# A change to a kernel

A Trainium2 kernel in raw Bass. Each change is traced through the code before it is run; then its result is given, and at the end why.

## The inputs

From the reference program:

~~~python
kernel_name = 'mk_audio_tower_d4_tok_audfeat256_r4_b3e719'
~~~

The reference program's inputs, by name, type and shape:

~~~text
x: float32 [16, 250, 64]
L0_tok_W_qry: float32 [64, 64]
L0_tok_W_key: float32 [64, 64]
L0_tok_v: float32 [64]
L0_tok_b: float32 [64]
L0_attn_Wq: float32 [64, 64]
L0_attn_bq: float32 [64]
L0_attn_Wk: float32 [64, 64]
L0_attn_bk: float32 [64]
L0_attn_Wv: float32 [64, 64]
L0_attn_bv: float32 [64]
L0_ffn_attention_mask: float32 [8, 1, 1, 1024]
L0_ffn_wr: float32 [64, 1]
L0_ffn_br: float32 [1]
L0_ffn_w1: float32 [64, 256]
L0_ffn_b1: float32 [256]
L0_ffn_w2: float32 [256, 64]
L0_ffn_b2: float32 [64]
L1_attn_Wqkv: float32 [192, 64]
L1_attn_bqkv: float32 [192]
L1_attn_Wproj: float32 [64, 64]
L1_attn_bproj: float32 [64]
L1_attn_temperature: float32 [1, 8, 1, 1]
L1_ffn_Wr: float32 [64, 64]
L1_ffn_br: float32 [64]
L1_ffn_W1: float32 [64, 64, 128]
L1_ffn_b1: float32 [64, 128]
L1_ffn_W2: float32 [64, 128, 64]
L1_ffn_b2: float32 [64, 64]
L2_attn_W_Q: float32 [64, 64]
L2_attn_W_K: float32 [64, 64]
L2_attn_W_V: float32 [64, 64]
L2_ffn_Wr: float32 [64, 8]
L2_ffn_br: float32 [8]
L2_ffn_W1: float32 [8, 64, 64]
L2_ffn_b1: float32 [8, 64]
L2_ffn_g1: float32 [8, 64]
L2_ffn_be1: float32 [8, 64]
L2_ffn_m1: float32 [8, 64]
L2_ffn_v1: float32 [8, 64]
L2_ffn_W2: float32 [8, 64, 64]
L2_ffn_b2: float32 [8, 64]
L2_ffn_g2: float32 [8, 64]
L2_ffn_be2: float32 [8, 64]
L2_ffn_m2: float32 [8, 64]
L2_ffn_v2: float32 [8, 64]
L2_ffn_Wo: float32 [8, 64, 64]
L2_ffn_bo: float32 [8, 64]
L3_attn_ln_gamma: float32 [64]
L3_attn_ln_beta: float32 [64]
L3_attn_Wq: float32 [64, 64]
L3_attn_bq: float32 [64]
L3_attn_Wk: float32 [64, 64]
L3_attn_bk: float32 [64]
L3_attn_Wv: float32 [64, 64]
L3_attn_bv: float32 [64]
L3_attn_Wpos: float32 [64, 64]
L3_attn_bpos: float32 [64]
L3_attn_Wo: float32 [64, 64]
L3_attn_bo: float32 [64]
L3_attn_u_bias: float32 [1, 4, 1, 16]
L3_attn_v_bias: float32 [1, 4, 1, 16]
L3_ffn_W1: float32 [64, 256]
L3_ffn_b1: float32 [256]
L3_ffn_Wg: float32 [256, 8]
L3_ffn_bg: float32 [8]
L3_ffn_Wd: float32 [8, 256, 64]
L3_ffn_bd: float32 [8, 64]
~~~

## The kernel

This version passes the check below. Parts that the changes do not touch are left out, as marked.

~~~python
from contextlib import ExitStack
import numpy as np
import concourse.bass as bass
from concourse import mybir
F32 = mybir.dt.float32
I32 = mybir.dt.int32
U32 = mybir.dt.uint32
BF16 = mybir.dt.bfloat16
ALU = mybir.AluOpType
ACT = mybir.ActivationFunctionType
AX = mybir.AxisListType
SEQS, FRAMES, FEAT, WINDOW = 16, 250, 64, 9
POS = FRAMES - WINDOW + 1
PAIRS = SEQS // 2
COLS = PAIRS * POS
TILE = POS // 2
TILES = 2 * PAIRS
# ... lines 18 to 24 left out
def tile(j):
    return slice(j * TILE, (j + 1) * TILE)
# ... lines 27 to 81 left out
def layer_norm(nc, name, h, x, w, ps):
    with Stage(nc, name) as s:
# ... lines 84 to 90 left out
        with nc.Block() as block:
# ... lines 92 to 115 left out
            def _(dve):
# ... lines 117 to 120 left out
                dve.reciprocal(rstd[:], std[:]).then_inc(rstd_ready, 1)
# ... lines 122 to 125 left out
def window_attention(nc, x_dram, h, w, ps):
    with Stage(nc, "win") as s:
        frames = s.sb("frames", [128, PAIRS, FRAMES])
        query = s.sb("query", [128, PAIRS, POS])
        key = s.sb("key", [128, PAIRS, FRAMES])
# ... lines 131 to 134 left out
        total = s.sb("total", [TILE, TILES * 2])
# ... lines 136 to 140 left out
        turned, top_ready, less_top, exp_ready = s.sem("turned"), s.sem("top_ready"), s.sem("less_top"), s.sem("exp_ready")
        total_ready, inverse_ready, weight_ready = s.sem("total_ready"), s.sem("inverse_ready"), s.sem("weight_ready")
        rows_turned, rows_kept = s.sem("rows_turned"), s.sem("rows_kept")
        spread_ready, product_ready, added = s.sem("spread_ready"), s.sem("product_ready"), s.sem("added")
        with nc.Block() as block:
# ... lines 146 to 185 left out
            def _(act):
# ... lines 187 to 197 left out
                act.activation(token[:], token[:], ACT.Exp).then_inc(exp_ready, 1)
# ... lines 199 to 202 left out
            def _(dve):
                for c in range(CHUNKS):
                    dve.wait_ge(key_ready, c + 1)
                    dve.tensor_copy(key[:, 2 * c:2 * c + 2, :], ps[4 + c][:, :2 * FRAMES].rearrange("p (b n) -> p b n", b=2)).then_inc(key_kept, 1)
                dve.wait_ge(key_kept, CHUNKS)
                dve.wait_ge(query_kept, CHUNKS)
                for o in range(WINDOW):
                    dve.tensor_tensor(hidden[:, o], query[:], key[:, :, o:o + POS], ALU.add).then_inc(sum_ready, 1)
# ... lines 211 to 215 left out
                dve.wait_ge(exp_ready, 1)
                dve.tensor_reduce(total[:], token[:], AX.X, ALU.add).then_inc(total_ready, 1)
                dve.wait_ge(total_ready, 1)
                dve.reciprocal(top[:], total[:]).then_inc(inverse_ready, 1)
                dve.wait_ge(inverse_ready, 1)
# ... lines 221 to 239 left out
def batch_axis_attention(nc, h, x, w, ps):
    blocks, hd = 8, 8
    with Stage(nc, "mix") as s:
        pos_major = {n: s.sb(n + "_pos", [TILE, 2, blocks, SEQS, hd]) for n in ("query", "key", "value")}
        entry_major = {n: s.sb(n + "_entry", [128, COLS]) for n in ("query", "key", "value")}
        row_major = {n: s.sb(n + "_row", [TILE, TILES, 128]) for n in ("key", "value")}
        mixed = s.sb("mixed", [TILE, 2, SEQS, blocks, hd])
        top = s.sb("top", [TILE, 2 * blocks])
        total = s.sb("total", [TILE, 2 * blocks])
        inverse = s.sb("inverse", [TILE, 2 * blocks])
# ... lines 250 to 264 left out
        mixed_ready, mixed_kept, back_ready, h_ready = (s.sem(n) for n in ("mixed_ready", "mixed_kept", "back_ready", "h_ready"))
# ... lines 266 to 268 left out
        with nc.Block() as block:
            @block.tensor
            def _(pe):
# ... lines 272 to 287 left out
                turn("key", 0, key_entry_ready)
# ... lines 289 to 292 left out
                turn_rows("key", 0, key_row_ready)
# ... lines 294 to 296 left out
                for n in range(2):
                    pe.wait_ge(key_row_kept, 4)
                    for k in range(4):
                        for t in range(2):
                            i = 2 * (4 * n + k) + t
                            mm = pe.matmul(ps[n][:, 128 * k:128 * k + 128], row_major["key"][:, i], row_major["value"][:, i],
# ... lines 303 to 313 left out
                pe.wait_ge(mixed_kept, 4)
# ... lines 315 to 321 left out
            def _(act):
                for b in range(4):
                    act.wait_ge(key_entry_ready, b + 1)
                    act.activation(entries("key", b), ps[b][:, :CHUNK].rearrange("p (k c) -> p k c", k=4), ACT.Copy).then_inc(key_entry_kept, 1)
# ... lines 326 to 329 left out
                for g in range(blocks):
                    rows_ = entry_major["key"][:, g * POS:(g + 1) * POS]
                    act.activation(rows_, rows_, ACT.Exp, bias=key_top[:, g:g + 1], accum_out=key_total[:, g:g + 1]).then_inc(key_exp, 1)
                for b in range(4):
                    act.wait_ge(key_row_ready, b + 1)
                    act.activation(row_major["key"][:, 4 * b:4 * b + 4, :], ps[b][0:TILE, :].rearrange("p (k e) -> p k e", k=4), ACT.Copy).then_inc(key_row_kept, 1)
# ... lines 336 to 342 left out
            def _(dve):
                for j in range(TILES):
                    dve.wait_ge(qkv_ready, j + 1)
                    for i, n in enumerate(("query", "key", "value")):
# ... lines 347 to 355 left out
                dve.tensor_reduce(key_top[:], entry_major["key"][:].rearrange("p (g n) -> p g n", n=POS), AX.X, ALU.max, negate=True).then_inc(key_top_ready, 1)
# ... lines 357 to 360 left out
                dve.tensor_reduce(total[:], wide, AX.X, ALU.add).then_inc(q_total, 1)
                dve.wait_ge(q_total, 1)
                dve.reciprocal(inverse[:], total[:]).then_inc(q_inverse, 1)
                dve.wait_ge(q_inverse, 1)
                dve.tensor_scalar(top[:], inverse[:], float(SEQS * hd) ** 0.5, None, ALU.mult).then_inc(q_inverse, 1)
                dve.wait_ge(key_exp, blocks)
                dve.reciprocal(key_inverse[:], key_total[:]).then_inc(key_inverse_ready, 1)
                dve.wait_ge(key_inverse_ready, 1)
                for g in range(blocks):
                    rows_ = entry_major["key"][:, g * POS:(g + 1) * POS]
# ... lines 371 to 376 left out
                for t in range(2):
                    for n in range(2):
                        dve.wait_ge(mixed_ready, 2 * t + n + 1)
                        dst = mixed[:, t, :, 4 * n:4 * n + 4].rearrange("p r h j -> p h r j")
                        dve.tensor_copy(dst, ps[4 + 2 * t + n][0:TILE, :].rearrange("p (h r j) -> p h r j", h=4, r=SEQS)).then_inc(mixed_kept, 1)
# ... lines 382 to 478 left out
def taylor_attention(nc, h, x, w, ps):
    heads, hd, feats, group = 8, 8, 45, 8
# ... lines 481 to 483 left out
    with Stage(nc, "tay") as s:
# ... lines 485 to 493 left out
        inverse = s.sb("inverse", [TILE, 2, 4 * heads])
# ... lines 495 to 514 left out
        with nc.Block() as block:
# ... lines 516 to 588 left out
            def _(dve):
# ... lines 590 to 598 left out
                dve.reciprocal(norm2[:], norm[:]).then_inc(norm_inverse, 1)
# ... lines 600 to 612 left out
                for p in range(PAIRS):
                    dve.wait_ge(y_ready, 4 * p + 4)
                    got = ps[p % 4][0:TILE, 0:288].rearrange("p (n e) -> p n e", e=hd + 1)
                    dve.reciprocal(inverse[:, p % 2].unsqueeze(2), got[:, :, 0:1]).then_inc(y_inverse, 1)
                    dve.wait_ge(y_inverse, p + 1)
                    dve.tensor_tensor(y[:, 2 * p:2 * p + 2].rearrange("p j a h e -> p (j a h) e"), got[:, :, 1:],
                                      inverse[:, p % 2].unsqueeze(2).to_broadcast([TILE, 4 * heads, hd]), ALU.mult).then_inc(y_kept, 1)
# ... lines 620 to 640 left out
def expert_routing(nc, x, w, ps, r):
    cols = 2 * TILES
    tokens = r["tokens"]
    with Stage(nc, "route") as s:
# ... lines 645 to 654 left out
        before = s.sb("before", [TILE, EXPERTS, cols], BF16)
# ... lines 656 to 683 left out
        with nc.Block() as block:
            @block.tensor
            def _(pe):
# ... lines 687 to 704 left out
                for half in range(2):
                    for d in range(2):
                        pe.wait_ge(hot_tiles, 4 * half + 3 + d)
                        for k in range(cols):
                            mm = pe.matmul(ps[5 + d][:, 0:128], lane_hot[:, k], (tile_high if d == 0 else tile_hot)[:, k],
                                           start=(half + k == 0), stop=(half == 1 and k == cols - 1))
# ... lines 711 to 734 left out
            def _(dve):
# ... lines 736 to 755 left out
                dve.reciprocal(r["gates"][:, 0], denominator[:]).then_inc(gates_ready, 1)
# ... lines 757 to 801 left out
                for half in range(2):
                    mine = slice(cols * half, cols * half + cols)
                    if half:
# ... lines 805 to 807 left out
                    dve.wait_ge(hot_tiles, 4 * half + 2)
                    dve.tensor_scalar(tile_high[:], tile_hot, w["moe_high"][0:TILE, :], None, ALU.mult).then_inc(hot_tiles, 1)
                    dve.wait_ge(hot_tiles, 4 * half + 3)
# ... lines 811 to 911 left out
def expert_sum(nc, h, w, ps, r):
    cols = 2 * TILES
    with Stage(nc, "sum") as s:
        rows_in = s.sb("rows_in", [TILE, cols, 2, FEAT])
        total = s.sb("total", [TILE, cols, FEAT])
        gathered = [s.sem(f"gathered{c}") for c in range(CHUNKS)]
        scaled, total_ready, out_ready, h_ready = s.sem("scaled"), s.sem("total_ready"), s.sem("out_ready"), s.sem("h_ready")
        with nc.Block() as block:
# ... lines 920 to 927 left out
            def _(dve):
                for c in range(CHUNKS):
# ... lines 930 to 934 left out
                    dve.tensor_tensor(total[:, mine], rows_in[:, mine, 0], rows_in[:, mine, 1], ALU.add).then_inc(total_ready, 1)
# ... lines 936 to 939 left out
            def _(pe):
                for c in range(CHUNKS):
                    pe.matmul(ps[c][:, :CHUNK], w["moe_b2"], r["combine_t"][:, chunk(c)], start=True, stop=False, skip_group_check=True)
                for c in range(CHUNKS):
                    pe.wait_ge(total_ready, c + 1)
                    for k in range(4):
                        j = 4 * c + k
                        mm = pe.matmul(ps[c][:, tile(k)], total[:, 2 * j:2 * j + 2].rearrange("p a f -> p (a f)"), w["ident"][0:TILE, 0:TILE],
# ... lines 948 to 968 left out
def retention(nc, h, x, w, ps):
    wide = POS + TILE
    with Stage(nc, "ret") as s:
        query = s.sb("query", [128, COLS])
        key = s.sb("key", [128, COLS])
# ... lines 974 to 978 left out
        with nc.Block() as block:
            @block.tensor
            def _(pe):
# ... lines 982 to 994 left out
                def scores(q):
# ... lines 996 to 998 left out
                    half = slice(64 * a, 64 * a + 64)
                    at = POS * p
                    pe.matmul(ps[4 + q % 4][0:TILE, 0:POS], key[half, tile(2 * p)], query[half, at:at + POS], start=True, stop=True)
                    pe.matmul(ps[4 + q % 4][0:TILE, POS:wide], key[half, tile(2 * p + 1)], query[half, at + TILE:at + POS], start=True, stop=True).then_inc(score_ready, 1)
# ... lines 1003 to 1020 left out
            def _(dve):
                for i, dst in enumerate((query, key)):
# ... lines 1023 to 1040 left out
            def _(pool):
                for i, dst in enumerate((query, key)):
# ... lines 1043 to 1045 left out
def soft_mixture(nc, h, x, w, ps):
    experts = 8
    with Stage(nc, "mixture") as s:
# ... lines 1049 to 1052 left out
        total = s.sb("total", [TILE, 2])
        inverse = s.sb("inverse", [TILE, 2])
# ... lines 1055 to 1061 left out
        (feat_ready, logits_ready, gate_steps, exp_ready, gate_spread, gate_kept, gate_turned, gate_t_kept, bias_ready, bias_kept,
         root_ready, scale_steps, up_ready, up_kept, mid_ready, mid_kept, gated, out_ready, h_ready) = (s.sem(n) for n in (
             "feat_ready logits_ready gate_steps exp_ready gate_spread gate_kept gate_turned gate_t_kept bias_ready bias_kept "
# ... lines 1065 to 1069 left out
        with nc.Block() as block:
# ... lines 1071 to 1109 left out
            def _(act):
# ... lines 1111 to 1113 left out
                act.activation(gate_tmp[:], gate_tmp[:], ACT.Exp).then_inc(exp_ready, 1)
# ... lines 1115 to 1140 left out
            def _(dve):
                dve.tensor_reduce(feat[:], x[:].rearrange("q (p n) -> q n p", n=POS), AX.X, ALU.add).then_inc(feat_ready, 1)
                dve.wait_ge(root_ready, 2)
                dve.reciprocal(scale[:], root[:]).then_inc(scale_steps, 1)
# ... lines 1145 to 1160 left out
                dve.wait_ge(exp_ready, 1)
                dve.tensor_reduce(total[:], gate_tmp[:], AX.X, ALU.add).then_inc(gate_steps, 1)
                dve.wait_ge(gate_steps, 4)
                dve.reciprocal(inverse[:], total[:]).then_inc(gate_steps, 1)
                dve.wait_ge(gate_steps, 5)
                dve.tensor_tensor(gate[:], gate_tmp[:], inverse[:].unsqueeze(2).to_broadcast([TILE, 2, experts]), ALU.mult).then_inc(gate_steps, 1)
# ... lines 1167 to 1179 left out
def relative_attention(nc, h, x, w, ps):
    heads, hd, reach, near = 4, 16, 30, TILE + 29
    first_near = [0, POS - near]
    with Stage(nc, "rel") as s:
        xg = s.sb("xg", [128, COLS])
        query_u = s.sb("query_u", [128, heads, COLS])
        query_v = s.sb("query_v", [128, COLS])
        key = s.sb("key", [128, COLS])
        value = s.sb("value", [TILE, TILES, 128])
        turn_a = s.sb("turn_a", [128, heads, COLS])
# ... lines 1190 to 1197 left out
        near_b = [s.sb(f"near{t}", [TILE, 2, heads, POS]) for t in range(2)]
        scores = s.sb("scores", [TILE, 2, heads, POS])
        top = s.sb("top", [TILE, 2, heads])
        total = s.sb("total", [TILE, 2, heads])
        inverse = s.sb("inverse", [TILE, 2, heads])
# ... lines 1203 to 1209 left out
        (dot_ready, near_ready, near_kept, far_added, score_kept, top_ready, exp_ready, prob_turned, prob_kept, mixed_ready,
         inverse_ready, mixed_kept, back_ready, back_kept, out_ready, h_ready) = (s.sem(n) for n in (
             "dot_ready near_ready near_kept far_added score_kept top_ready exp_ready prob_turned prob_kept mixed_ready "
             "inverse_ready mixed_kept back_ready back_kept out_ready h_ready").split())
        with nc.Block() as block:
            @block.tensor
            def _(pe):
# ... lines 1217 to 1220 left out
                for c in range(CHUNKS):
                    if c == 3:
                        pe.wait_ge(edge_steps, 1)
                    pe.matmul(ps[4 + c][:, :CHUNK], w["rel_k"], xg[:, chunk(c)], start=True, stop=True).then_inc(k_ready, 1)
                for b in range(4):
                    pe.wait_ge(k_kept, b + 1)
                    for k in range(4):
                        mm = pe.matmul(ps[4 + b][0:TILE, 128 * k:128 * k + 128], xg[:, tile(4 * b + k)], w["rel_v"], start=True, stop=True)
                    mm.then_inc(v_ready, 1)
                pe.wait_ge(q_kept, 5 * CHUNKS)
                pe.wait_ge(edge_steps, 5)
                for j in range(TILES):
                    mm = pe.matmul(ps[0][0:TILE, 24 * j:24 * j + 24], query_v[:, tile(j)], edge_wide[:].rearrange("p i e -> p (i e)"), start=True, stop=True)
                mm.then_inc(edge_ready, 1)
                pe.wait_ge(v_kept, 4)
                for n in range(heads * CHUNKS):
                    hh, c = n // CHUNKS, n % CHUNKS
                    if n >= 3:
                        pe.wait_ge(turn_scaled, 2 * (n - 3) + 2)
                    pe.matmul(ps[1 + 2 * (n % 3)][:, :CHUNK], w["rel_pos"][:, 128 * hh:128 * hh + 128], query_v[:, chunk(c)], start=True, stop=True)
                    pe.matmul(ps[2 + 2 * (n % 3)][:, :CHUNK], w["rel_pos_s"][:, 128 * hh:128 * hh + 128], query_v[:, chunk(c)], start=True, stop=True).then_inc(turn_ready, 1)
            @block.scalar
            def _(act):
                for c in range(CHUNKS):
                    act.activation(xg[:, chunk(c)], x[:, chunk(c)], ACT.Identity, scale=w["rel_gamma"], bias=w["rel_beta"]).then_inc(x_ready, 1)
                act.wait_ge(biases, 3)
                for c in range(CHUNKS):
                    act.wait_ge(q_ready, c + 1)
                    for hh in range(heads):
                        act.activation(query_u[:, hh, chunk(c)], ps[c][:, :CHUNK], ACT.Identity, scale=w["rel_head"][:, hh:hh + 1], bias=bias_u[:, hh:hh + 1]).then_inc(q_kept, 1)
                    act.activation(query_v[:, chunk(c)], ps[c][:, :CHUNK], ACT.Identity, scale=float(hd) ** -0.5, bias=bias_v[:]).then_inc(q_kept, 1)
            @block.vector
            def _(dve):
                dve.tensor_scalar(bias_u[:], w["rel_head"], w["rel_qu"][:, 0:1], None, ALU.mult).then_inc(biases, 1)
                dve.wait_ge(biases, 1)
                dve.scalar_tensor_tensor(bias_u[:], w["rel_head"], w["rel_qu"][:, 1:2], bias_u[:], ALU.mult, ALU.add).then_inc(biases, 1)
                dve.tensor_scalar(bias_v[:], w["rel_qu"][:, 0:1], w["rel_qu"][:, 2:3], float(hd) ** -0.5, ALU.add, ALU.mult).then_inc(biases, 1)
                dve.wait_ge(edge_w_ready, 1)
                dve.tensor_tensor(edge_w[:, 0:2], ps[7][:, 0:2], w["rel_posb"].to_broadcast([128, 2]), ALU.add).then_inc(edge_steps, 1)
                dve.tensor_copy(edge_w[:, 2:3], w["rel_posb"]).then_inc(edge_steps, 1)
                dve.wait_ge(edge_steps, 2)
                for i in range(3):
                    dve.tensor_scalar(edge_wide[:, i], w["rel_head8"], edge_w[:, i:i + 1], None, ALU.mult).then_inc(edge_steps, 1)
                for c in range(CHUNKS):
                    dve.wait_ge(k_ready, c + 1)
                    dve.tensor_scalar(key[:, chunk(c)], ps[4 + c][:, :CHUNK], w["rel_kb"], None, ALU.add).then_inc(k_kept, 1)
                for b in range(4):
                    dve.wait_ge(v_ready, b + 1)
                    dve.tensor_tensor(value[:, 4 * b:4 * b + 4], ps[4 + b][0:TILE, :].rearrange("p (k f) -> p k f", k=4),
                                      w["rel_vb"][0:TILE, :].unsqueeze(1).to_broadcast([TILE, 4, 128]), ALU.add).then_inc(v_kept, 1)
                dve.wait_ge(edge_ready, 1)
                dve.tensor_copy(edge[:].rearrange("p j i e -> p (j i e)"), ps[0][0:TILE, 0:24 * TILES]).then_inc(edge_kept, 1)
                dve.wait_ge(edge_kept, 1)
                dve.tensor_tensor(right[:], edge[:, :, 1], edge[:, :, 0], ALU.subtract).then_inc(edge_done, 1)
                dve.tensor_tensor(shift[:], edge[:, :, 0], edge[:, :, 2], ALU.subtract).then_inc(edge_done, 1)
                for n in range(heads * CHUNKS):
                    hh, c = n // CHUNKS, n % CHUNKS
                    dve.wait_ge(turn_ready, n + 1)
                    if n >= 2:
                        dve.wait_ge(turned, n - 1)
                    for k in range(2):
                        table = w["rel_t"][:, POS * k:POS * k + POS].unsqueeze(1).to_broadcast([128, 2, POS])
                        out = turn_a[:, hh, chunk(c)] if k == 0 else turn_b[:, n % 2]
                        dve.tensor_tensor(out.rearrange("p (b n) -> p b n", b=2), ps[1 + k + 2 * (n % 3)][:, :CHUNK].rearrange("p (b n) -> p b n", b=2),
                                          table, ALU.mult).then_inc(turn_scaled, 1)
                dve.wait_ge(edge_done, 2)
            @block.gpsimd
            def _(pool):
                for t in range(2):
                    pool.memset(near_b[t][:], 0.0).then_inc(zeroed, 1)
                for n in range(heads * CHUNKS):
                    hh, c = n // CHUNKS, n % CHUNKS
                    pool.wait_ge(turn_scaled, 2 * n + 2)
                    pool.tensor_tensor(turn_a[:, hh, chunk(c)], turn_a[:, hh, chunk(c)], turn_b[:, n % 2], ALU.add).then_inc(turned, 1)
                pool.wait_ge(zeroed, 2)
        units = 2 * SEQS
        unit = [(u // 4, u % 2, (u // 2) % 2) for u in range(units)]
        with nc.Block() as block:
            @block.tensor
            def _(pe):
# ... lines 1301 to 1317 stand in the diff
                            pe.wait_ge(prob_kept, 2 * (u - 1) + b + 1)
                        for k in range(4):
                            if k % 2 == 0:
                                pe.wait_ge(exp_ready, heads * u + 2 * b + k // 2 + 1)
                            mm = pe.transpose(ps[4 + b][0:TILE, tile(k)], scores[:, u % 2, 2 * b + k // 2, tile(k % 2)], w["ident"][0:TILE, 0:TILE])
                        mm.then_inc(prob_turned, 1)
                def mix(u):
                    p, a, t = unit[u]
                    if u >= 2:
                        pe.wait_ge(mixed_kept, u - 1)
                    for hh in range(heads):
                        pe.wait_ge(prob_kept, 2 * u + hh // 2 + 1)
                        for k in range(2):
                            mm = pe.matmul(ps[6 + u % 2][0:TILE, hd * hh:hd * hh + hd], probs_t[:, u % 2, hh // 2, tile(2 * (hh % 2) + k)],
                                           value[:, 2 * p + k, 64 * a + hd * hh:64 * a + hd * hh + hd], start=(k == 0), stop=(k == 1))
                    mm.then_inc(mixed_ready, 1)
                for n in range(units + 2):
                    if n < units:
                        dots(n)
                    if 1 <= n <= units:
                        turn_probs(n - 1)
                    if n >= 2:
                        mix(n - 2)
                pe.wait_ge(mixed_kept, units)
                for j in range(TILES):
                    mm = pe.transpose(ps[j // 4][:, tile(j % 4)], mixed[:, j].rearrange("p a h e -> p (a h e)"), w["ident"][0:TILE, 0:TILE])
                    if j % 4 == 3:
                        mm.then_inc(back_ready, 1)
                for c in range(CHUNKS):
                    pe.wait_ge(back_kept, c + 1)
                    pe.matmul(ps[4 + c][:, :CHUNK], w["rel_o"], mixed_f[:, chunk(c)], start=True, stop=True).then_inc(out_ready, 1)
            @block.scalar
# ... lines 1350 to 1355 stand in the diff
                def keep_probs(u):
                    for b in range(2):
                        act.wait_ge(prob_turned, 2 * u + b + 1)
                        if u >= 2 and b == 0:
                            act.wait_ge(mixed_ready, u - 1)
                        act.activation(probs_t[:, u % 2, b], ps[4 + b][0:TILE, :CHUNK], ACT.Copy).then_inc(prob_kept, 1)
                for n in range(units + 1):
                    if n < units:
                        exps(n)
                    if n >= 1:
                        keep_probs(n - 1)
                for c in range(CHUNKS):
                    act.wait_ge(back_ready, c + 1)
                    act.activation(mixed_f[:, chunk(c)], ps[c][:, :CHUNK], ACT.Copy).then_inc(back_kept, 1)
            @block.vector
            def _(dve):
# ... lines 1372 to 1388 stand in the diff
                    dve.wait_ge(far_added, heads * (u + 1))
                    dve.tensor_tensor(scores[:, u % 2], scores[:, u % 2], near_b[t][:, (u // 4) % 2], ALU.add).then_inc(score_kept, 1)
                    dve.wait_ge(score_kept, u + 1)
# ... lines 1392 to 1410 stand in the diff
                dve.wait_ge(h_ready, CHUNKS)
def best_expert_ffn(nc, h, x, w, ps, out_dram):
    experts, blocks = 8, 2
    cols = 2 * TILES
    with Stage(nc, "top1") as s:
        hidden = s.sb("hidden", [128, blocks, 2, COLS])
        prob = s.sb("prob", [TILE, cols, experts])
        part = s.sb("part", [TILE, cols, experts])
        best = s.sb("best", [TILE, cols])
        total = s.sb("total", [TILE, cols])
        inverse = s.sb("inverse", [TILE, cols])
        gate_t = s.sb("gate_t", [experts, cols, TILE])
        scaled = s.sb("scaled", [TILE, 4, experts, FEAT])
        summed = s.sb("summed", [TILE, 2, FEAT])
        final = s.sb("final", [TILE, cols, FEAT])
        (up_ready, up_kept, logits_ready, steps, exp_ready, gate_turned, gate_kept, y_ready, y_scaled, rest_ready, y_summed,
         final_ready, stored) = (s.sem(n) for n in (
             "up_ready up_kept logits_ready steps exp_ready gate_turned gate_kept y_ready y_scaled rest_ready y_summed final_ready stored").split())
        with nc.Block() as block:
            @block.tensor
            def _(pe):
                for n in range(16):
                    c, m, a = n // 4, (n // 2) % 2, n % 2
                    if n >= 8:
                        pe.wait_ge(up_kept, n - 7)
                    half = slice(64 * a, 64 * a + 64)
                    pe.matmul(ps[n % 8][:, :CHUNK], w["top_1"][half, 128 * m:128 * m + 128], x[half, chunk(c)], start=True, stop=True).then_inc(up_ready, 1)
                pe.wait_ge(up_kept, 16)
                for col in range(cols):
                    j, a = col // 2, col % 2
                    for m in range(blocks):
                        mm = pe.matmul(ps[0][0:TILE, 8 * col:8 * col + 8], hidden[:, m, a, tile(j)], w["top_g"][:, 8 * m:8 * m + 8], start=(m == 0), stop=(m == 1))
                mm.then_inc(logits_ready, 1)
                def experts_of(n):
                    if n >= 4:
                        pe.wait_ge(y_scaled, n - 3)
                    for m in range(blocks):
                        mm = pe.matmul(ps[4 + n % 4][0:TILE, :], hidden[:, m, n % 2, tile(n // 2)], w["top_d"][:, 512 * m:512 * m + 512], start=(m == 0), stop=(m == 1))
                    mm.then_inc(y_ready, 1)
                for n in range(4):
                    experts_of(n)
                pe.wait_ge(steps, 10)
                for b in range(8):
                    if b >= 4:
                        pe.wait_ge(gate_kept, b - 3)
                    for k in range(4):
                        mm = pe.transpose(ps[b % 4][0:experts, tile(k)], prob[:, 4 * b + k], w["ident"][0:TILE, 0:TILE])
                    mm.then_inc(gate_turned, 1)
                pe.wait_ge(gate_kept, 8)
                for n in range(cols):
                    if n >= 4:
                        experts_of(n)
                        pe.wait_ge(final_ready, n - 3)
                    pe.matmul(ps[n % 4][0:TILE, 0:FEAT], gate_t[:, n], w["top_bd"][0:experts, :], start=True, stop=False)
                    pe.matmul(ps[n % 4][0:TILE, 0:FEAT], h[:, tile(n // 2)], w["ident"][:, 64 * (n % 2):64 * (n % 2) + 64], start=False, stop=True).then_inc(rest_ready, 1)
            @block.scalar
            def _(act):
                for n in range(16):
                    c, m, a = n // 4, (n // 2) % 2, n % 2
                    act.wait_ge(up_ready, n + 1)
                    act.activation(hidden[:, m, a, chunk(c)], ps[n % 8][:, :CHUNK], ACT.Gelu, bias=w["top_b1"][:, m:m + 1]).then_inc(up_kept, 1)
                act.wait_ge(steps, 3)
                act.activation(prob[:], prob[:], ACT.Exp).then_inc(exp_ready, 1)
                for b in range(8):
                    act.wait_ge(gate_turned, b + 1)
                    act.activation(gate_t[:, 4 * b:4 * b + 4], ps[b % 4][0:experts, :CHUNK].rearrange("p (k n) -> p k n", k=4), ACT.Copy).then_inc(gate_kept, 1)
            @block.vector
            def _(dve):
                wide = [TILE, cols, experts]
                dve.wait_ge(logits_ready, 1)
                dve.tensor_tensor(prob[:], ps[0][0:TILE, 0:8 * cols].rearrange("p (a e) -> p a e", e=experts), w["top_bg"][0:TILE, :].unsqueeze(1).to_broadcast(wide), ALU.add).then_inc(steps, 1)
                dve.wait_ge(steps, 1)
                dve.tensor_reduce(best[:], prob[:], AX.X, ALU.max).then_inc(steps, 1)
                dve.wait_ge(steps, 2)
                dve.tensor_tensor(prob[:], prob[:], best[:].unsqueeze(2).to_broadcast(wide), ALU.subtract).then_inc(steps, 1)
                dve.wait_ge(exp_ready, 1)
                dve.tensor_reduce(total[:], prob[:], AX.X, ALU.add).then_inc(steps, 1)
                dve.wait_ge(steps, 4)
                dve.reciprocal(inverse[:], total[:]).then_inc(steps, 1)
                dve.wait_ge(steps, 5)
                dve.tensor_tensor(prob[:], prob[:], inverse[:].unsqueeze(2).to_broadcast(wide), ALU.mult).then_inc(steps, 1)
# ... lines 1492 to 1498 left out
                dve.tensor_reduce(best[:], part[:], AX.X, ALU.min).then_inc(exp_ready, 1)
                dve.wait_ge(exp_ready, 2)
                dve.tensor_tensor(part[:], w["top_iota"][0:TILE, :].unsqueeze(1).to_broadcast(wide), best[:].unsqueeze(2).to_broadcast(wide), ALU.is_equal).then_inc(exp_ready, 1)
                dve.wait_ge(exp_ready, 3)
# ... lines 1503 to 1537 left out
def parts(i):
# ... lines 1539 to 1542 left out
    half = np.arange(128) // 64
# ... lines 1544 to 1557 left out
    add(0, "mean", (half[:, None] == half[None, :]) / 64.0)
# ... lines 1559 to 1658 left out
    add(7, "rel_s", both(es))
# ... lines 1660 to 1671 left out
def pack(i):
    where, blocks, at, groups = {}, [], 0, {}
    for group, name, a in sorted(parts(i), key=lambda p: p[0]):
# ... lines 1675 to 1692 left out
        ps = [ctx.enter_context(nc.psum_tensor(f"bank{b}", [128, 512], F32)) for b in range(8)]
# ... lines 1694 to 1736 left out
~~~

## The check

Each version is built for the chip and then run in the instruction-level simulator with its race detector on. The run must end, and the outputs must be finite and agree with the reference within bounds. A version can fail by a data race, a semaphore race, a deadlock, NaN or inf, wrong values, a read of memory that it has not written, or a refusal by the build. The simulator fills memory that was never written with NaN and refuses most reads of bytes that still belong to an earlier tile. The race detector takes semaphore waits and drains, with what follows from them, as order. Queue order serves between TensorE's matmuls and transposes, except in the row-tile case below; on another engine it does not order a compute instruction's write after an earlier compute instruction's read, whatever the distance. It also counts as data races, when nothing orders them, two engines on one PSUM bank and 32-partition quadrant, reads included; two matmuls from different row tiles of one tiling mode into one bank and quadrant; and two Pool instructions in which different Q7 cores both read or both write the same 16 partitions, the cores being counted from each operand's start partition. A wait on an engine's compute instruction covers its earlier compute instructions. Most reads of SBUF or PSUM bytes last written under another tensor's name are refused, padding included.

## Change 1, to the kernel above

~~~diff
--- before.py
+++ after.py
@@ -1301,17 +1301,16 @@
                 def dots(u):
                     p, a, t = unit[u]
                     half = slice(64 * a, 64 * a + 64)
-                    if u:
-                        pe.wait_ge(near_kept, heads * u)
-                        pe.wait_ge(far_added, heads * u)
                     for hh in range(heads):
-                        mm = pe.matmul(ps[2 + hh // 2][0:TILE, near * (hh % 2):near * (hh % 2) + near], turn_a[half, hh, tile(2 * p + t)],
-                                       w["rel_s"][half, first_near[t]:first_near[t] + near], start=True, stop=True)
-                    mm.then_inc(near_ready, 1)
+                        if u and hh % 2 == 0:
+                            pe.wait_ge(near_kept, heads * (u - 1) + hh + 2)
+                        pe.matmul(ps[2 + hh // 2][0:TILE, near * (hh % 2):near * (hh % 2) + near], turn_a[half, hh, tile(2 * p + t)],
+                                  w["rel_s"][half, first_near[t]:first_near[t] + near], start=True, stop=True).then_inc(near_ready, 1)
                     for hh in range(heads):
-                        mm = pe.matmul(ps[hh // 2][0:TILE, POS * (hh % 2):POS * (hh % 2) + POS], query_u[half, hh, tile(2 * p + t)],
-                                       key[half, POS * p:POS * p + POS], start=True, stop=True)
-                    mm.then_inc(dot_ready, 1)
+                        if u and hh % 2 == 0:
+                            pe.wait_ge(far_added, heads * (u - 1) + hh + 2)
+                        pe.matmul(ps[hh // 2][0:TILE, POS * (hh % 2):POS * (hh % 2) + POS], query_u[half, hh, tile(2 * p + t)],
+                                  key[half, POS * p:POS * p + POS], start=True, stop=True).then_inc(dot_ready, 1)
                 def turn_probs(u):
                     for b in range(2):
                         if u:
@@ -1350,6 +1349,8 @@
             def _(act):
                 def exps(u):
                     act.wait_ge(top_ready, 2 * u + 2)
+                    if u >= 2:
+                        act.wait_ge(inverse_ready, u - 1)
                     for hh in range(heads):
                         row = scores[:, u % 2, hh]
                         act.activation(row, row, ACT.Exp, bias=top[:, u % 2, hh:hh + 1], accum_out=total[:, u % 2, hh:hh + 1]).then_inc(exp_ready, 1)
@@ -1372,17 +1373,19 @@
                 def keep_scores(u):
                     p, a, t = unit[u]
                     j, at = 2 * p + t, first_near[t]
-                    dve.wait_ge(near_ready, u + 1)
                     if u >= 4:
                         dve.wait_ge(score_kept, u - 3)
                     for hh in range(heads):
+                        if hh % 2 == 0:
+                            dve.wait_ge(near_ready, heads * u + hh + 2)
                         dve.scalar_tensor_tensor(near_b[t][:, (u // 4) % 2, hh, at:at + near], ps[2 + hh // 2][0:TILE, near * (hh % 2):near * (hh % 2) + near],
                                                  shift[:, j, 4 * a + hh:4 * a + hh + 1], w["rel_near"][0:TILE, near * t:near * t + near],
                                                  ALU.subtract, ALU.mult).then_inc(near_kept, 1)
-                    dve.wait_ge(dot_ready, u + 1)
                     if u >= 2:
                         dve.wait_ge(prob_turned, 2 * (u - 1))
                     for hh in range(heads):
+                        if hh % 2 == 0:
+                            dve.wait_ge(dot_ready, heads * u + hh + 2)
                         dve.scalar_tensor_tensor(scores[:, u % 2, hh], w["rel_right"][0:TILE, POS * t:POS * t + POS], right[:, j, 4 * a + hh:4 * a + hh + 1],
                                                  ps[hh // 2][0:TILE, POS * (hh % 2):POS * (hh % 2) + POS], ALU.mult, ALU.add).then_inc(far_added, 1)
                     dve.wait_ge(near_kept, heads * (u + 1))
@@ -1392,19 +1395,24 @@
                     if u >= 2:
                         dve.wait_ge(exp_ready, heads * (u - 1))
                     dve.tensor_reduce(top[:, u % 2], scores[:, u % 2], AX.X, ALU.max, negate=True).then_inc(top_ready, 2)
+                def invert(u):
+                    dve.wait_ge(exp_ready, heads * (u + 1))
+                    if u >= 2:
+                        dve.wait_ge(mixed_kept, u - 1)
+                    dve.reciprocal(inverse[:, u % 2], total[:, u % 2]).then_inc(inverse_ready, 1)
                 def keep_mixed(u):
                     p, a, t = unit[u]
-                    dve.wait_ge(exp_ready, heads * (u + 1))
-                    dve.reciprocal(inverse[:, u % 2], total[:, u % 2]).then_inc(inverse_ready, 1)
                     dve.wait_ge(inverse_ready, u + 1)
                     dve.wait_ge(mixed_ready, u + 1)
                     dve.tensor_tensor(mixed[:, 2 * p + t, a], ps[6 + u % 2][0:TILE, 0:64].rearrange("p (h e) -> p h e", h=heads),
                                       inverse[:, u % 2].unsqueeze(2).to_broadcast([TILE, heads, hd]), ALU.mult).then_inc(mixed_kept, 1)
                 for n in range(units + 2):
                     if n >= 2:
-                        keep_mixed(n - 2)
+                        invert(n - 2)
                     if n < units:
                         keep_scores(n)
+                    if n >= 2:
+                        keep_mixed(n - 2)
                 for c in range(CHUNKS):
                     dve.wait_ge(out_ready, c + 1)
                     dve.scalar_tensor_tensor(h[:, chunk(c)], ps[4 + c][:, :CHUNK], w["rel_ob"], h[:, chunk(c)], ALU.add, ALU.add).then_inc(h_ready, 1)
~~~

### Trace

1. The diff, hunk by hunk.
 - `dots(u)`: the joint waits on `near_kept` and `far_added` at `heads * u` become one wait per bank pair. `near_ready` and `dot_ready` now rise once per matmul. Banks 2 and 3 (near) and 0 and 1 (dot).
 - `exps(u)`: a new wait on `inverse_ready` at `u - 1` when `u >= 2`; it concerns `total`.
 - `keep_scores(u)`: the waits on `near_ready` and `dot_ready` move into the head loops, at `heads * u + hh + 2` for even `hh`.
 - The reciprocal moves to `invert(u)`, with a new `mixed_kept` wait. The loop order becomes invert, keep_scores, keep_mixed.

2. Near producer against consumer. Four increments per unit give 4u+1 to 4u+4. For u=0, DVE waits for 2 at hh=0 and 4 at hh=2. For u=17 it waits for 70 and 72; for u=31, 126 and 128. `ps[2 + hh // 2]` puts heads 0,1 in bank 2 and heads 2,3 in bank 3, so 4u+2 means both writers of bank 2 are done and 4u+4 both writers of bank 3. Could DVE read bank 2 while head 1 is being written? The threshold is hh+2 rather than hh+1, so no. Bank 3 may still be written meanwhile, but that is another bank. The Trainium skill says matmuls start and complete in program order, so the counts name definite matmuls. Columns reach 300 (near = 150), and 484 for the dots, inside 512.

3. Reuse of near banks. `pe.wait_ge(near_kept, heads * (u - 1) + hh + 2)` gives 2 and 4 at u=1, 66 and 68 at u=17, 122 and 124 at u=31. `near_kept` rises once per head in head order, so 4(u-1)+2 means DVE has read both halves of bank 2 for u-1, and 4u those of bank 3. The dot side has the same arithmetic: DVE waits 4u+2, 4u+4 on `dot_ready`, and PE waits 4(u-1)+2, 4u on `far_added` for banks 0 and 1.

4. Row tiles. `half` starts at 64a and a = u % 2, so neighbouring units use different row tiles into the same bank. Without the joint wait, can unit u's bank 2 matmul meet unit u-1's? The chain is: matmuls of u-1 in bank 2, `near_ready` 4(u-1)+2, DVE reads, `near_kept` 4(u-1)+2, matmul of u. Each bank has its own such chain, so the two row tiles are ordered in every shared bank. Within one unit all matmuls use one row tile. The two matmuls in a bank both use `start=True`; the second clears bits, not data, as the Trainium skill's PSUM page states, and nothing accumulates afterwards.

5. `near_b` and `scores`. Units u and u+1 with a=0,1 share `near_b[t][:, (u//4)%2]`. Does the write of u+1 follow the read of u? `keep_scores(u)` has `dve.wait_ge(score_kept, u + 1)` after the add that reads it, so DVE has already waited. The `scores[:, u % 2]` writes come after `dve.wait_ge(prob_turned, 2 * (u - 1))`, which is unit u-2's second transpose group; that follows its exps and, through `top_ready`, its max reduction. The near writes of u still precede the add through `near_kept` at 4(u+1).

6. `total`. Act writes `total[:, u % 2]` in `exps(u)`, and the reader of the old value is the reciprocal of u-2. Formerly `keep_mixed(u-2)` with its waits stood before `keep_scores(u)`. Now `act.wait_ge(inverse_ready, u - 1)` covers it: reciprocals 0 to u-2 are u-1 increments (1 at u=2, 30 at u=31). `invert(u)` reads only after `exp_ready` reaches 4(u+1), all four accumulator outputs.

7. `inverse`. `invert(u)` overwrites the slot last read by `keep_mixed(u-2)`; the wait `mixed_kept` at u-1 is met exactly by multiplications 0 to u-2. At u=2 that is 1, at u=31 it is 30. `keep_mixed(u)` waits `inverse_ready` at u+1 before reading, so same-engine read after write has its semaphore. At n, only `invert` up to n-2 has been issued, so a later reciprocal cannot overwrite early.

8. `top`. The max of u waits `exp_ready` at 4(u-1), the exps of u-2; this slot is safe and unchanged.

9. Deadlock, by round n.
 - DVE `invert(n-2)` needs `exps(n-2)`, which needs `keep_scores(n-2)` and `invert(n-4)`; both are issued earlier. Its `mixed_kept` n-3 comes from `keep_mixed(n-4)`, in round n-2.
 - `keep_scores(n)` needs `dots(n)` and `turn_probs(n-2)`. `dots(n)` needs `keep_scores(n-1)`, and on the PE queue lies behind `mix(n-3)`, which needs `keep_probs(n-3)` and `keep_mixed(n-5)`. `keep_probs(n-3)` follows `exps(n-2)` on Act. All are earlier.
 - `keep_mixed(n-2)` needs `mix(n-2)`, behind `dots(n)` and `turn_probs(n-1)`. The latter needs `exps(n-1)`, whose `inverse_ready` n-2 comes from `invert(n-3)` in round n-1, and `keep_probs(n-2)`, which Act issues after `exps(n-1)` but which needs only `turn_probs(n-2)` and `mix(n-4)`.
 - `exps(n)` needs `keep_scores(n)` and `invert(n-2)`, both of which DVE reaches before `keep_mixed(n-2)`.
 First rounds: n=0 and 1 have no inverts. At n=2 `invert(0)` needs `exp_ready` 4 from `exps(0)`, which waits only on `top_ready` 2. Last rounds: n=32 and 33 run invert and keep_mixed for 30 and 31, with `turn_probs(31)` at n=32 fed by `exps(31)`. No cycle appears.

10. `mix` banks 6 and 7. `mixed_kept` u-1 covers the read of u-2 in `ps[6 + u % 2]`, although that read now comes after `keep_scores`. `probs_t` reuse waits `mixed_ready` u-1. Both counts hold.

11. Tail. `pe.wait_ge(mixed_kept, units)` is the last DVE multiplication; it covers the DVE reads of banks 0 to 3 before the final transposes. `out` writes banks 4 to 7 after `back_kept`, behind Act's last `keep_probs`.

12. Semaphores and legality. `near_ready` and `dot_ready` rise only on PE, and `inverse_ready` and `mixed_kept` only on DVE, so thresholds name unique increments. No operand or allocation is new.

13. Weighing. No fault was found on the printed lines. The riskiest new access is the PE write into bank 2 or 0 for unit u while DVE still works on the pair's other bank, across row tiles. It is closed by `pe.wait_ge(near_kept, heads * (u - 1) + hh + 2)` and its `far_added` twin. `total` is closed by the added `inverse_ready` wait. The forecast is a pass.

Verdict before the run: it passes the check (chance of passing: 94 in 100).

### Result

The version passed the check.

## Why change 1 passed

A near version failed with a data race:

~~~text
RaceCondition: Single-core race (core 0)
WRITE(rel_total) without proper synchronization with prior op READ(rel_total) which is DVE instruction #694, but this WRITE is only synchronized with DVE instructions through #693.
Prior Instruction I-7584 : DVE Reciprocal wait:S[rel_exp_ready]>=4 out=[dt.float32@rel_inverse_set:[[8, 121], [1, 4]]] in=[dt.float32@rel_total_set:[[8, 121], [1, 4]]]  update:S[rel_inverse_ready]++1
[cut]
~~~

From that version to this one:

~~~diff
--- before.py
+++ after.py
@@ -1350,4 +1350,6 @@
                 def exps(u):
                     act.wait_ge(top_ready, 2 * u + 2)
+                    if u >= 2:
+                        act.wait_ge(inverse_ready, u - 1)
                     for hh in range(heads):
                         row = scores[:, u % 2, hh]
@@ -1394,8 +1396,11 @@
                         dve.wait_ge(exp_ready, heads * (u - 1))
                     dve.tensor_reduce(top[:, u % 2], scores[:, u % 2], AX.X, ALU.max, negate=True).then_inc(top_ready, 2)
+                def invert(u):
+                    dve.wait_ge(exp_ready, heads * (u + 1))
+                    if u >= 2:
+                        dve.wait_ge(mixed_kept, u - 1)
+                    dve.reciprocal(inverse[:, u % 2], total[:, u % 2]).then_inc(inverse_ready, 1)
                 def keep_mixed(u):
                     p, a, t = unit[u]
-                    dve.wait_ge(exp_ready, heads * (u + 1))
-                    dve.reciprocal(inverse[:, u % 2], total[:, u % 2]).then_inc(inverse_ready, 1)
                     dve.wait_ge(inverse_ready, u + 1)
                     dve.wait_ge(mixed_ready, u + 1)
@@ -1403,4 +1408,6 @@
                                       inverse[:, u % 2].unsqueeze(2).to_broadcast([TILE, heads, hd]), ALU.mult).then_inc(mixed_kept, 1)
                 for n in range(units + 2):
+                    if n >= 2:
+                        invert(n - 2)
                     if n < units:
                         keep_scores(n)
~~~

The weak place is `total[:, u % 2]`: `exps(u)` overwrites it through `accum_out`, while the reciprocal of unit u-2 reads it. In the starting kernel `keep_mixed(n - 2)`, reciprocal included, stood before `keep_scores(n)`, so `act.wait_ge(top_ready, 2 * u + 2)` covered that read as an earlier DVE instruction.

The near version kept the reciprocal inside `keep_mixed`, with no `keep_mixed(n - 2)` before `keep_scores(n)`. Its message names a WRITE of `rel_total` against DVE Reciprocal #694, waiting `rel_exp_ready` >= 4, so u=0. The write was synchronized only through #693. The writer is likely `exps(2)`; #693 is likely the max reduction of unit 2.

Here `invert(n - 2)` stands before `keep_scores(n)`, so `top_ready` covers the reciprocal again, and `act.wait_ge(inverse_ready, u - 1)` names it directly: 1 at u=2, 30 at u=31. By the check's rule that a wait covers earlier instructions, either closes this pair; each alone was not run in this version's arrangement.

Splitting `invert` from the late multiplication leaves `inverse[:, u % 2]` to guard: `dve.wait_ge(mixed_kept, u - 1)` holds the overwrite behind the multiplication of u-2. It is not the only order there: `keep_mixed(u - 1)` waits `inverse_ready` at u, a reciprocal issued after that multiplication, so by the covering rule that wait reaches it too. The rule is the check's: on DVE, queue order does not order a write after an earlier read.

On a chip. No chip run of this version is shown, and a pass in the simulator leaves that open.

The trace in hindsight. The forecast was right. Step 6 decided it: it paired the `total` write in `exps(u)` with the reciprocal of u-2 and closed it by `inverse_ready` at u-1. It left unsaid that `invert(u - 2)` still precedes `keep_scores(u)`, so `top_ready` covers the read too. Step 7 closed the matching `inverse` overwrite. No step's conclusion is found false; step 1's "one wait per bank pair" is wrong in wording, since there is one wait per bank, two per pair, as steps 2 and 3 count them. No step rested on left-out lines or a guess. The pass settles, for the simulator, the per-bank waits of steps 2 to 4 and the freedom from deadlock argued in step 9.

To carry over. When a read is moved later on its engine's queue, find which other engine's wait used to cover it by position, and check that a wait now reaches the read before its double-buffered slot is overwritten; do the same for the buffer that the moved instruction writes.
